# A change to a kernel

A Trainium2 kernel in raw Bass. Each change is traced through the code before it is run; then its result is given, and at the end why.

## The inputs

From the reference program:

~~~python
kernel_name = 'mk_lm_tower_d1_tok_ids768_r4_114790'
~~~

The reference program's inputs, by name, type and shape:

~~~text
x: int32 [4, 512]
L0_tok_tables: float32 [8, 4096, 24]
L0_tok_ln_scale: float32 [192]
L0_tok_ln_bias: float32 [192]
L0_attn_qkv_w: float32 [576, 192]
L0_attn_qkv_b: float32 [576]
L0_attn_proj_w: float32 [192, 192]
L0_attn_proj_b: float32 [192]
L0_ffn_gate_w: float32 [8, 192]
L0_ffn_w1: float32 [8, 192, 768]
L0_ffn_b1: float32 [8, 768]
L0_ffn_w2: float32 [8, 768, 192]
L0_ffn_b2: float32 [8, 192]
~~~

## The kernel

This version passes the check below. Parts that the changes do not touch are left out, as marked.

~~~python
from contextlib import ExitStack
import concourse.bass as bass
from concourse import mybir
F32 = mybir.dt.float32
BF16 = mybir.dt.bfloat16
I32 = mybir.dt.int32
U32 = mybir.dt.uint32
ALU = mybir.AluOpType
ACT = mybir.ActivationFunctionType
AX_X = mybir.AxisListType.X
P = 128
B, N, C = 4, 512, 192
NH, D = 12, 16
BUCKETS = 4096
CT = N // P
TILES = B * CT
KC, KW = 2, 96
GH = 4
GB = NH // GH
NG = B * GB
GC = GH * D
Q_PARTS, K_PARTS = "HMHMHL", "HHMMLH"
SD = len(Q_PARTS) * D
SLOTS = (4, 2)
UG = 2 * GH
VW = D + 1
E, HID = 8, 768
HC = HID // P
TOPK = 2
NBLK = (B * N * TOPK) // P + E - 1
# ... lines 31 to 37 stand in the diff
def schedule():
    ev = []
    def at(t, rank, kind, *args):
        ev.append((t, rank, kind, args))
    for b in range(B):
        a = GB * UG * b
        first = b == 0
        if first:
# ... lines 46 to 85 stand in the diff
EVENTS = schedule()
PSUM_KINDS = ("x_transpose", "q_proj", "k_proj", "v_proj", "max_unit", "max_row", "exp_unit", "normalise",
              "o_transpose", "proj_norm", "t_transpose", "sim_unit", "proj_out", "gate_transpose", "gate_logits")
UNIT = {ev: k for k, ev in enumerate(e for e in EVENTS if e[0] in PSUM_KINDS)}
SPLIT = {ev: k for k, ev in enumerate(e for e in EVENTS if e[0] in ("q_proj", "k_proj", "t_transpose"))}
def unit(kind, *args):
    return UNIT[(kind, args)]
def build(nc, ids, table, ln_scale, ln_bias, qkv_wt, qkv_b, proj_wt, proj_b, proj_wt_n, proj_b_n, gate_wt, w1, b1, w2, b2, out):
    ctx = ExitStack()
    with ctx:
        def sb(name, shape, dt=F32):
            return ctx.enter_context(nc.sbuf_tensor(name, shape, dt))
# ... lines 98 to 100 left out
        ident = sb("ident", [P, P])
        ids_sb = sb("ids_sb", [P, TILES], I32)
        rows_sb = sb("rows_sb", [P, TILES], I32)
        H = sb("H", [P, TILES, C])
        X = sb("X", [P, CT, C])
        X2 = sb("X2", [P, CT, C])
# ... lines 107 to 122 left out
        P1 = carve(arena1, at1, PRING * 2 * N).rearrange("p (s j n) -> p s j n", s=PRING, j=2)
        XT = carve(arena1, at1, KC * N).rearrange("p (k n) -> p k n", k=KC)
        WQKV = carve(arena1, at1, KC * 3 * C).rearrange("p (k m) -> p k m", k=KC)
        assert at1[0] <= W1B
        PART = KC * N // 2
# ... lines 128 to 135 stand in the diff
        KS = [[sb(f"KS{ps}_{i}", [SD + 2 * (ps == 0), GH, N], BF16)[:, :, :] for i in range(SLOTS[ps])] for ps in range(2)]
        assert at1[0] <= W1B
        w2_free = E * HC * C
        arena2 = sb("arena2", [P, B * CT * NH * VW + PRING * 2 * N + 2 * N])
        w2_sb = arena2[:, 0:w2_free].rearrange("p (e k d) -> p e k d", e=E, k=HC)
        at2 = [0]
        V = [carve(arena2, at2, CT * NH * VW).rearrange("p (c h w) -> p c h w", c=CT, h=NH) for _ in range(B)]
        P2 = carve(arena2, at2, PRING * 2 * N).rearrange("p (s j n) -> p s j n", s=PRING, j=2)
        ACCS = carve(arena2, at2, 2 * N).rearrange("p (s n) -> p s n", s=2)
# ... lines 145 to 151 stand in the diff
        MX = sb("MX", [P, 2, 4 * GH])
        MRH = sb("MRH", [4 * GH, 2, P], BF16)
        MRM = sb("MRM", [4 * GH, 2, P], BF16)
        rec = sb("rec", [P, CT, GH])
        x_flat, x_at = X[:, :, :].rearrange("p c d -> p (c d)"), [0]
        zeros = sb("zeros", [P, C])
        ones = sb("ones", [P, P])
        before = sb("before", [P, P])
# ... lines 160 to 178 left out
        OHR = 8
# ... lines 180 to 189 left out
        W1S = [carve(arena3, at3, KC * HID).rearrange("p (k h) -> p k h", k=KC) for _ in range(2)]
        HT = [carve(arena3, at3, HID).rearrange("p (k t) -> p k t", k=HC) for _ in range(2)]
        b2_b = carve(arena3, at3, E * C).rearrange("p (e d) -> p e d", e=E)
        XG = [T[:, i, :] for i in range(2)]
        XGT = [OT[:, :, i * P:(i + 1) * P] for i in range(2)]
        Y = [T[:, 2 + i, :] for i in range(2)]
# ... lines 196 to 206 stand in the diff
        ids_in, lnw_in, wqkv_in, pw_in, gt_in = (sem(s) for s in ("ids_in", "lnw_in", "wqkv_in", "pw_in", "gt_in"))
        ident_set, consts_set, ones_set, rows_ready = (sem(x) for x in ("ident_set", "consts_set", "ones_set", "rows_ready"))
        gathered = [sem(f"gathered{b}") for b in range(B)]
        filled = [sem(f"psum_filled{s}") for s in range(RING)]
        freed = [sem(f"psum_freed{s}") for s in range(RING)]
        hi_written, mid_written, lo_written, row_hi = (sem(x) for x in ("hi_written", "mid_written", "lo_written", "row_hi"))
# ... lines 213 to 215 left out
        qk_loaded = {x: [sem(f"{x}_loaded{s}") for s in range(SLOTS[0])] for x in "qk"}
        row_loaded = [sem(f"row_loaded{s}") for s in range(SLOTS[0])]
        sim_loaded = {x: [sem(f"sim_{x}_loaded{s}") for s in range(SLOTS[1])] for x in "qk"}
        pv_done = [sem("pv1_done"), sem("pv2_done")]
# ... lines 220 to 222 left out
        sq_done, t_ready, x2_ready = sem("sq_done"), sem("t_ready"), sem("x2_ready")
        x2_stored, h_stored = sem("x2_stored"), sem("h_stored")
# ... lines 225 to 234 left out
        def wait_filled(e, k):
            e.wait_ge(filled[k % RING], k // RING + 1)
        def wait_consumed(e, k):
            e.wait_ge(freed[k % RING], k // RING + 1)
        def part_rows(nm, g):
            return PARTS[nm][GC * (g % 2):GC * (g % 2) + GC, 0, :] if g < 2 else PARTS[nm][GC:2 * GC, 1, :]
        LOADS = 16 * len(Q_PARTS)
        def stack(eng, g, ps, dst, role, parts, done):
            for r, part in enumerate(parts):
# ... lines 244 to 257 stand in the diff
                e.wait_ge(s_, v)
        def over_blocks(eng, step):
            tail = 3
            step(0, 0)
            step(1, 1)
            with eng.Fori(1, (NBLK - tail) // 2) as pair:
# ... lines 264 to 267 left out
        with nc.Block() as block:
            @block.sync
            def _(sp):
                sp.dma_start(ids_sb[:, :].rearrange("p (b c) -> p b c", b=B),
                             ids.rearrange("b (p c) -> p b c", c=CT)).then_inc(ids_in, 16)
                sp.dma_start(scale_b[:, :], ln_scale.partition_broadcast(P)).then_inc(lnw_in, 16)
                sp.dma_start(bias_b[:, :], ln_bias.partition_broadcast(P)).then_inc(lnw_in, 16)
                sp.dma_start(WQKV[0:KW], qkv_wt.rearrange("(k p) m -> p k m", k=KC)).then_inc(wqkv_in, 16)
                sp.dma_start(WQKV[KW:KW + 1, 0, :], qkv_b.unsqueeze(0)).then_inc(wqkv_in, 16)
                sp.dma_start(PW[0:KW], proj_wt.rearrange("(k p) m -> p k m", k=KC)).then_inc(pw_in, 16)
                sp.dma_start(PW[KW:KW + 1, 0, :], proj_b.unsqueeze(0)).then_inc(pw_in, 16)
                sp.dma_start(PWN[0:KW], proj_wt_n.rearrange("(k p) m -> p k m", k=KC)).then_inc(pw_in, 16)
                sp.dma_start(PWN[KW:KW + 1, 0, :], proj_b_n.unsqueeze(0)).then_inc(pw_in, 16)
                sp.dma_start(GT[:, :, :], gate_wt.rearrange("(k p) e -> p k e", k=KC)).then_inc(gt_in, 16)
                for kind, args in EVENTS:
                    if kind == "load_qk":
                        g, = args
                        load_qk(sp, g, QS[0], "Q", Q_PARTS)
                    elif kind == "max_row":
                        g, = args
                        wait_consumed(sp, unit("max_row", g))
                        for r, m in enumerate((MRH, MRM)):
                            sp.dma_start(QS[0][g % SLOTS[0]][SD + r:SD + r + 1, :, :].rearrange("o h n -> o (h n)"),
                                         m[:, g % 2, :]).then_inc(row_loaded[g % SLOTS[0]], 16)
                    elif kind == "load_sim":
# ... lines 293 to 299 stand in the diff
                            sp.wait_ge(zeros_set, 1)
# ... lines 301 to 310 stand in the diff
                        sp.dma_start(x2_rows[rows, :].rearrange("(p c) d -> p c d", c=CT), X2[:, :, :]).then_inc(x2_stored, 16)
                        sp.dma_start(out[rows, :].rearrange("(p c) d -> p c d", c=CT),
                                     H[:, CT * b:CT * (b + 1), :]).then_inc(h_stored, 16)
                sp.wait_ge(lists_ready, 1)
                sp.dma_start(b2_b, b2.partition_broadcast(P)).then_inc(b2_in, 16)
                sp.wait_ge(scattered, 16 * NBLK)
            @block.gpsimd
            def _(pool):
                pool.memset(ident[:, :], 0.0).then_inc(pool_step, 1)
# ... lines 320 to 339 left out
                                   pattern=[[1, P]], channel_multiplier=-1)
                pool.affine_select(out=not_first[:, :, :], in_=not_first[:, :, :], compare_op=ALU.is_gt, fill=0.0, base=0,
                                   pattern=[[0, E], [1, TILES]], channel_multiplier=0).then_inc(iotas_set, 1)
                for kind, args in EVENTS:
# ... lines 344 to 350 stand in the diff
                    elif kind == "load_sim":
                        load_sim(pool, args[0], KS[1], "k", K_PARTS)
                def gather(j):
                    if j >= 2:
# ... lines 355 to 359 left out
                pool.wait_ge(x2_stored, 16 * B)
                for j in range(3):
                    gather(j)
                pool.wait_ge(h_stored, 16 * B)
                pool.wait_ge(dump_in, 16)
                for j in range(NBLK):
# ... lines 366 to 370 left out
                    pool.indirect_dma_start(out, bass.IndirectOffsetOnAxis(ap=slot_dest[:, j:j + 1], axis=0), Y[j % 2], None,
                                            compute_op=ALU.add).then_inc(scattered, 16)
            @block.scalar
            def _(act):
                for kind, args in EVENTS:
                    if kind not in PSUM_KINDS and kind not in ("pv", "mid"):
                        continue
# ... lines 378 to 389 stand in the diff
                        continue
                    k = unit(kind, *args)
# ... lines 392 to 404 stand in the diff
                                      "t_transpose": [sim_loaded["q"], sim_loaded["k"]]}[kind]
# ... lines 406 to 457 stand in the diff
                    act.wait_ge(hid_filled, j + 1)
                    wait_past(act, y_filled, j - 1)
                    act.activation(HT[i].rearrange("p k t -> p (k t)"), hid_ps[i], ACT.Gelu).then_inc(hid_done, 1)
                over_blocks(act, step)
            @block.vector
            def _(dve):
# ... lines 464 to 477 left out
                def norm_stats(mean_var, rstd, src, eps):
                    n = src.shape[1]
                    for c in range(n):
                        last = dve.bn_stats(stats[:, c, :], src[:, c, :])
                    link(last)
                    for c in range(n):
                        last = dve.bn_aggr(mean_var[:, c, :], stats[:, c, :])
                    link(last)
                    rsqrt(rstd, mean_var[:, :, 1], 0.0, eps, n)
                def norm_apply(dst, src, mean_var, rstd):
                    for c in range(src.shape[1]):
                        last = dve.tensor_scalar(dst[:, c, :], src[:, c, :], mean_var[:, c, 0:1], rstd[:, c:c + 1],
                                                 ALU.subtract, ALU.mult)
                    return last
                def layer_norm(dst, src, eps):
                    n = src.shape[1]
                    norm_stats(mv[:, 0:n, :], nt[3][:, 0:n], src, eps)
                    return norm_apply(dst, src, mv, nt[3])
# ... lines 496 to 499 left out
                for kind, args in EVENTS:
                    k = unit(kind, *args) if kind in PSUM_KINDS else None
                    if kind == "embed_norm":
                        b0, b1 = args
                        h = H[:, CT * b0:CT * b1, :]
                        for b in range(b0, b1):
                            dve.wait_ge(gathered[b], 16 * CT)
# ... lines 507 to 511 left out
                    elif kind == "attn_stats":
                        b0, b1 = args
                        tiles = slice(CT * b0, CT * b1)
                        norm_stats(mv_x[:, tiles, :], rstd_x[:, tiles], H[:, tiles, :], 1e-5)
                    elif kind == "attn_norm":
                        b, = args
                        tiles = slice(CT * b, CT * (b + 1))
# ... lines 519 to 525 stand in the diff
                                dve.memset(KS[0][n][SD:SD + 2, :, :], 1.0)
                            dve.memset(acc[0], 0.0)
                            dve.memset(acc[1], 0.0)
                            for n in range(B):
                                last = dve.memset(V[n][:, :, :, D:VW], 1.0)
                            last.then_inc(ones_set, 1)
# ... lines 532 to 596 stand in the diff
                m, r = col["m"][:, :], col["r"][:, :]
                wait_consumed(dve, unit("gate_logits", B - 1))
                dve.wait_ge(iotas_set, 1)
                link(dve.tensor_reduce(m, LG[:, :, :], AX_X, ALU.max))
                dve.tensor_tensor(a, LG[:, :, :], per_expert(m), ALU.subtract).then_inc(shifted, 1)
                dve.wait_ge(exped, 1)
                link(dve.tensor_reduce(m, bb, AX_X, ALU.add))
# ... lines 604 to 650 left out
                rows = row_f[:, :, :].rearrange("p n t -> p (n t)")
# ... lines 652 to 674 left out
                def step(j, i):
# ... lines 676 to 681 left out
                    dve.tensor_tensor(Y[i], y_ps[i], b2_b[:, bass.ds(e, 1), :].rearrange("p o d -> p (o d)"), ALU.add).then_inc(y_biased, 1)
                    dve.wait_ge(y_biased, j + 1)
                    dve.tensor_scalar(Y[i], Y[i], slot_weight[:, bass.ds(j, 1)], None, ALU.mult).then_inc(y_weighted, 1)
                dve.wait_ge(w1_in, 16 * (E + 1))
# ... lines 686 to 688 left out
                dve.wait_ge(b2_in, 16)
                over_blocks(dve, step)
            @block.tensor
            def _(pe):
# ... lines 693 to 716 stand in the diff
                        continue
                    k = unit(kind, *args)
                    s = slot(k)
# ... lines 720 to 726 stand in the diff
                        elif kind == "gate_transpose":
                            pe.wait_ge(x2_ready, b + 1)
                        elif kind == "t_transpose":
                            pe.wait_ge(t_ready, b + 1)
                        else:
# ... lines 732 to 821 stand in the diff
                pe.wait_ge(chosen, 1)
                pe.wait_ge(iotas_set, 1)
                pe.matmul(psum[:, 0, 0:P], before[:, :], chose, start=True, stop=True)
                pe.matmul(psum[:, 1, 0:P], ones[:, :], chose, start=True, stop=True).then_inc(counted, 1)
                pe.wait_ge(tags_ready, 1)
                for q in range(NQ):
                    pe.wait_ge(row_ready, q + 1)
                    last = pe.matmul(psum[:, 2, 0:2 * NBLK], oh_row[:, q % OHR, :], tag[:, q, :, :].rearrange("p s j -> p (s j)"),
                                     start=q == 0, stop=q == NQ - 1)
                    last.then_inc(row_used if q < NQ - 1 else listed, 1)
                def turn(j, i):
                    pe.wait_ge(xg_loaded[i], 8 * (j + 2 - i))
                    wait_past(pe, xgt_ready, j - 1)
                    for kc in range(KC):
                        last = pe.transpose(xgt_ps[i][:, kc, :], XG[i][:, kc * KW:(kc + 1) * KW], ident[:, :])
                    last.then_inc(xgt_filled, 1)
                def first_layer(j, i):
# ... lines 839 to 841 left out
                    for hc in range(HC):
                        for kc in range(KC):
                            rows = KW + (kc == 0)
                            last = pe.matmul(hid_ps[i][:, hc * P:(hc + 1) * P], W1S[i][0:rows, kc, hc * P:(hc + 1) * P],
                                             XGT[i][0:rows, kc, :], start=kc == 0, stop=kc == KC - 1)
                    last.then_inc(hid_filled, 1)
                def second_layer(j, i):
# ... lines 849 to 851 left out
                    for hc in range(HC):
                        last = pe.matmul(y_ps[i], HT[i][:, hc, :], w2_sb[:, bass.ds(e, 1), hc, :].rearrange("p o d -> p (o d)"),
# ... lines 854 to 867 left out
def kernel(x, L0_tok_tables, L0_tok_ln_scale, L0_tok_ln_bias, L0_attn_qkv_w, L0_attn_qkv_b, L0_attn_proj_w,
# ... lines 869 to 888 left out
    args = [nc.dram_tensor(k, a.shape, mybir.dt.from_np(a.dtype), kind="ExternalInput").ap() for k, a in arrays.items()]
# ... lines 890 to 893 left out
~~~

## The check

Each version is built for the chip and then run in the instruction-level simulator with its race detector on. The run must end, and the outputs must be finite and agree with the reference within bounds. A version can fail by a data race, a semaphore race, a deadlock, NaN or inf, wrong values, a read of memory that it has not written, or a refusal by the build. The simulator fills memory that was never written with NaN and refuses most reads of bytes that still belong to an earlier tile. The race detector takes semaphore waits and drains, with what follows from them, as order. Queue order serves between TensorE's matmuls and transposes, except in the row-tile case below; on another engine it does not order a compute instruction's write after an earlier compute instruction's read, whatever the distance. It also counts as data races, when nothing orders them, two engines on one PSUM bank and 32-partition quadrant, reads included; two matmuls from different row tiles of one tiling mode into one bank and quadrant; and two Pool instructions in which different Q7 cores both read or both write the same 16 partitions, the cores being counted from each operand's start partition. A wait on an engine's compute instruction covers its earlier compute instructions. Most reads of SBUF or PSUM bytes last written under another tensor's name are refused, padding included.

## Change 1, to the kernel above

~~~diff
--- before.py
+++ after.py
@@ -31,7 +31,7 @@
 DUMP = B * N
 QSCALE = D ** -0.5
 SIM_SCALE = 10.0
-RING = 3
+RING = 6
 PRING = 6
 RSQRT_MAGIC = 0x5F3759DF
 OFF_C, OFF_E = 11, 52
@@ -46,40 +46,47 @@
             at(-9, 0, "embed_norm", 0, 1)
             at(-3, 1, "embed_norm", 1, B)
             at(1, 1, "attn_stats", 1, B)
-        at(-8 if first else a - 17, 0, "attn_norm", b)
-        at(-7 if first else a - 15, 0, "x_transpose", b)
-        at(-6 if first else a - 14, 0, "q_proj", b)
-        at(-5 if first else a - 13, 0, "k_proj", b)
-        at(-5 if first else a - 13, 1, "mid", "q_proj", b)
-        at(-4 if first else a - 12, 0, "v_proj", b)
-        at(-4 if first else a - 12, 1, "mid", "k_proj", b)
+        at(-8 if first else a - 21, 0, "attn_norm", b)
+        for j in range(2):
+            h = j / 2
+            at(-7 + h if first else a - 17 + h, 0, "x_transpose", b, j)
+            at(-6 + h if first else a - 15 + j, 0, "q_proj", b, j)
+            at(-5 + h if first else a - 14.5 + j, 0, "k_proj", b, j)
+            at(-5 + h if first else a - 14 + j, 1, "mid", "q_proj", b, j)
+            at(-4 + h if first else a - 12.5 + j, 0, "v_proj", b, j)
+            at(-4 + h if first else a - 13.5 + j, 1, "mid", "k_proj", b, j)
         d = a + GB * UG - UG + OFF_C + UG + 3
-        at(d + 1, 6, "o_transpose", b, 0)
-        at(d + 2, 6, "proj_norm", b)
+        f = a + GB * UG - UG + OFF_E + UG + 4
+        for j in range(2):
+            h = j / 2
+            at(d + h, 6, "o_transpose", b, 0, j)
+            at(d + 1.5 + h, 6, "proj_norm", b, j)
+            at(d + 5 + h, 6, "t_transpose", b, j)
+            at(d + 6 + h, 6, "mid", "t_transpose", b, j)
+            at(f + h, 6, "o_transpose", b, 1, j)
+            at(f + 2 + h, 6, "proj_out", b, j)
+            at(f + 8.5 + h, 6, "gate_transpose", b, j)
         at(d + 4, 6, "unit_tokens", b)
-        at(d + 5, 6, "t_transpose", b)
-        at(d + 6, 6, "mid", "t_transpose", b)
-        f = a + GB * UG - UG + OFF_E + UG + 4
-        at(f + 1, 6, "o_transpose", b, 1)
-        at(f + 2, 6, "proj_out", b)
-        at(f + 5, 6, "gate_transpose", b)
-        at(f + 6, 6, "gate_logits", b)
+        at(f + 3, 6, "out_norm", b)
+        at(f + 10, 6, "gate_logits", b)
     for g in range(NG):
         a = UG * g
-        at(-3 + g % GB if g < GB else a - 7, 1, "load_qk", g)
+        at(-3 + g % GB if g < GB else a - (10 if g % GB else 8), 1, "load_qk", g)
         for q in range(UG):
-            at(a + q, 2, "max_unit", g, q)
-            at(a + OFF_C + q, 3, "exp_unit", g, q)
-            at(a + OFF_E + q, 4, "sim_unit", g, q)
+            for j in range(2):
+                at(a + q + j / 2, 2, "max_unit", g, q, j)
+                at(a + OFF_C + q + j / 2, 3, "exp_unit", g, q, j)
+                at(a + OFF_E + q + j / 2, 4, "sim_unit", g, q, j)
             at(a + OFF_E + q + 1, 0, "mask", g, q)
         at(a + UG, 5, "max_row", g)
         for u in range(2):
-            at(a + OFF_C + 5 + 4 * u, 5, "pv", g, u, 0)
-            at(a + OFF_E + 6 + 4 * u, 5, "pv", g, u, 1)
-        at(a + OFF_C + UG + 2, 5, "normalise", g, 0)
-        at(a + OFF_E + UG + 3, 5, "normalise", g, 1)
+            for j in range(2):
+                at(a + OFF_C + 4.5 + 4 * u + j / 2, 5, "pv", g, u, j, 0)
+                at(a + OFF_E + 5 + 4 * u + j / 2, 5, "pv", g, u, j, 1)
+        at(a + OFF_C + UG + 3, 5, "normalise", g, 0)
+        at(a + OFF_E + UG + 4, 5, "normalise", g, 1)
         b = g // GB
-        ready = GB * UG * b + GB * UG - UG + OFF_C + UG + 3 + 5
+        ready = GB * UG * b + GB * UG - UG + OFF_C + UG + 3 + 6
         at(max(ready + 1, a + OFF_E - 8), 7, "load_sim", g)
     ev.sort(key=lambda e: (e[0], e[1]))
     return [(kind, args) for _, _, kind, args in ev]
@@ -128,8 +135,8 @@
         arena3 = sb("arena3", [P, 9 * PART + 2 * KC * N])
         PARTS = {nm: arena3[:, i * PART:(i + 1) * PART].bitcast(BF16).rearrange("p (k n) -> p k n", k=KC)
                  for i, nm in enumerate(r + part for r in "QKT" for part in "HML")}
-        REST = [arena3[:, 9 * PART + i * KC * N:9 * PART + (i + 1) * KC * N].rearrange("p (k n) -> p k n", k=KC)
-                for i in range(2)]
+        RESTS = 2 * KC
+        REST = [arena3[:, 9 * PART + i * N:9 * PART + (i + 1) * N] for i in range(RESTS)]
         QS = [[carve(arena1, at1, GH * N // 2)[0:SD + 2].bitcast(BF16).rearrange("p (h n) -> p h n", h=GH) if i < 3
                else sb(f"QS0_{i}", [SD + 2, GH, N], BF16)[:, :, :] for i in range(SLOTS[0])],
               [sb(f"QS1_{i}", [SD, GH, N], BF16)[:, :, :] for i in range(SLOTS[1])]]
@@ -145,7 +152,6 @@
         O = [sb(f"O{ps}", [P, CT, C]) for ps in range(2)]
         OT = sb("OT", [KW + 1, KC, N])
         T = sb("T", [P, CT, C])
-        SQ = X2[:, :, :].rearrange("p (j c) d -> p j (c d)", j=2)
         PW = sb("PW", [KW + 1, KC, C])
         PWN = sb("PWN", [KW + 1, KC, C])
         GT = sb("GT", [KW, KC, E])
@@ -196,11 +202,9 @@
         psum = ctx.enter_context(nc.psum_tensor("psum", [P, 8, N], F32))
         acc = [psum[:, 6, :], psum[:, 7, :]]
         def slot(k):
-            return psum[:, 2 * (k % RING):2 * (k % RING) + 2, :]
-        def slot4(k):
-            return slot(k).rearrange("p j (c n) -> p (j c) n", c=2)
-        def slot2(k, c):
-            return slot(k)[:, c // 2, (c % 2) * C:(c % 2 + 1) * C]
+            return psum[:, k % RING, :]
+        def slot_tiles(k):
+            return psum[:, k % RING, 0:2 * C].rearrange("p (c d) -> p c d", c=2)
         hid_ps = [psum[:, 2 * i:2 * i + 2, :].rearrange("p b n -> p (b n)")[:, 0:HID] for i in range(2)]
         xgt_ps = [psum[0:KW, 4 + i, 0:KC * P].rearrange("p (k t) -> p k t", k=KC) for i in range(2)]
         y_ps = [psum[:, 6 + i, 0:C] for i in range(2)]
@@ -244,14 +248,14 @@
                 eng.dma_start(dst[g % SLOTS[ps]][r * D:(r + 1) * D, :, :].rearrange("d h n -> d (h n)"),
                               part_rows(role + part, g % GB)).then_inc(done, 16)
         def load_qk(eng, g, dst, role, parts):
-            eng.wait_ge(lo_written, SPLIT[({"Q": "q_proj", "K": "k_proj"}[role], (g // GB,))] + 1)
+            eng.wait_ge(lo_written, SPLIT[({"Q": "q_proj", "K": "k_proj"}[role], (g // GB, 1))] + 1)
             if g >= SLOTS[0]:
-                wait_filled(eng, unit("exp_unit", g - SLOTS[0], UG - 1))
+                wait_filled(eng, unit("exp_unit", g - SLOTS[0], UG - 1, 1))
             stack(eng, g, 0, dst, role, parts, qk_loaded[role.lower()][g % SLOTS[0]])
         def load_sim(eng, g, dst, side, parts):
-            eng.wait_ge(lo_written, SPLIT[("t_transpose", (g // GB,))] + 1)
+            eng.wait_ge(lo_written, SPLIT[("t_transpose", (g // GB, 1))] + 1)
             if g >= SLOTS[1]:
-                wait_filled(eng, unit("sim_unit", g - SLOTS[1], UG - 1))
+                wait_filled(eng, unit("sim_unit", g - SLOTS[1], UG - 1, 1))
             stack(eng, g, 1, dst, "T", parts, sim_loaded[side][g % SLOTS[1]])
         def wait_past(e, s_, v):
             if not isinstance(v, int) or v > 0:
@@ -293,7 +297,7 @@
                         g, = args
                         load_sim(sp, g, QS[1], "q", Q_PARTS)
                         if g == NG - 1:
-                            sp.wait_ge(pv_done[0], 2 * NG)
+                            sp.wait_ge(pv_done[0], 4 * NG)
                             for e in range(E):
                                 sp.dma_start(w1_sb[0:KW, e], w1[e].rearrange("(k p) h -> p k h", k=KC)).then_inc(w1_in, 16)
                             sp.dma_start(w1_sb[KW:KW + 1, :, 0, :], b1.unsqueeze(0)).then_inc(w1_in, 16)
@@ -301,10 +305,10 @@
                             sp.dma_start(out[DUMP:DUMP + P, :], zeros[:, :]).then_inc(dump_in, 16)
                     elif kind == "normalise" and args == (NG - 1, 1):
                         wait_filled(sp, unit("normalise", NG - 1, 1))
-                        sp.wait_ge(pv_done[0], 2 * NG)
+                        sp.wait_ge(pv_done[0], 4 * NG)
                         for e in range(E):
                             sp.dma_start(w2_sb[:, e], w2[e].rearrange("(k p) d -> p k d", p=P)).then_inc(w2_in, 16)
-                    elif kind == "proj_out":
+                    elif kind == "out_norm":
                         b, = args
                         sp.wait_ge(x2_ready, b + 1)
                         rows = slice(b * N, (b + 1) * N)
@@ -344,7 +348,8 @@
                     if kind == "mid":
                         n = SPLIT[(args[0], args[1:])]
                         pool.wait_ge(mid_written, n + 1)
-                        pool.tensor_tensor(PARTS[args[0][0].upper() + "L"], REST[n % 2], PARTS[args[0][0].upper() + "M"],
+                        part = args[0][0].upper()
+                        pool.tensor_tensor(PARTS[part + "L"][:, args[2], :], REST[n % RESTS], PARTS[part + "M"][:, args[2], :],
                                            ALU.subtract).then_inc(lo_written, 1)
                     elif kind == "load_qk":
                         load_qk(pool, args[0], KS[0], "K", K_PARTS)
@@ -378,12 +383,12 @@
                     if kind == "mid":
                         n = SPLIT[(args[0], args[1:])]
                         wait_consumed(act, unit(*args))
-                        act.activation(PARTS[args[0][0].upper() + "M"], REST[n % 2], ACT.Copy).then_inc(mid_written, 1)
+                        act.activation(PARTS[args[0][0].upper() + "M"][:, args[2], :], REST[n % RESTS], ACT.Copy).then_inc(mid_written, 1)
                         continue
                     if kind == "pv":
-                        g, u, ps = args
-                        if u == 1:
-                            act.wait_ge(pv_done[ps], 2 * g + 2)
+                        g, u, j, ps = args
+                        if (u, j) == (1, 1):
+                            act.wait_ge(pv_done[ps], 4 * g + 4)
                             if g >= 1:
                                 wait_filled(act, unit("normalise", g - 1, ps))
                             act.activation(ACCS[:, ps, :], acc[ps], ACT.Copy).then_inc(acc_saved[ps], 1)
@@ -392,13 +397,13 @@
                     done = freed[k % RING]
                     s = slot(k)
                     if kind == "x_transpose":
-                        b, = args
+                        b, j = args
                         wait_filled(act, k)
                         if b >= 1:
-                            wait_filled(act, unit("v_proj", b - 1))
-                        act.activation(XT[0:KW], s[0:KW], ACT.Copy).then_inc(done, 1)
+                            wait_filled(act, unit("v_proj", b - 1, 1))
+                        act.activation(XT[0:KW, j, :], s[0:KW], ACT.Copy).then_inc(done, 1)
                     elif kind in ("q_proj", "k_proj", "t_transpose"):
-                        b, = args
+                        b, j = args
                         wait_filled(act, k)
                         if b >= 1:
                             loaded = {"q_proj": [qk_loaded["q"]], "k_proj": [qk_loaded["k"]],
@@ -406,52 +411,47 @@
                             for side in loaded:
                                 for g in range(max(0, GB * b - len(side)), GB * b):
                                     act.wait_ge(side[g % len(side)], LOADS * (g // len(side) + 1))
-                        act.activation(PARTS[kind[0].upper() + "H"], s, ACT.Copy).then_inc(hi_written, 1)
+                        act.activation(PARTS[kind[0].upper() + "H"][:, j, :], s, ACT.Copy).then_inc(hi_written, 1)
                     elif kind == "v_proj":
-                        b, = args
+                        b, j = args
                         wait_filled(act, k)
-                        act.activation(V[b][:, :, :, 0:D],
-                                       slot4(k)[:, :, 0:C].rearrange("p c (h d) -> p c h d", d=D), ACT.Copy).then_inc(done, 1)
+                        act.activation(V[b][:, 2 * j:2 * j + 2, :, 0:D],
+                                       slot_tiles(k).rearrange("p c (h d) -> p c h d", d=D), ACT.Copy).then_inc(done, 1)
                     elif kind == "max_row":
                         g, = args
                         wait_filled(act, k)
                         if g >= 2:
                             act.wait_ge(row_loaded[(g - 2) % SLOTS[0]], 32 * ((g - 2) // SLOTS[0] + 1))
-                        act.activation(MRH[:, g % 2, :], s[0:4 * GH, 0, 0:P], ACT.Copy, scale=-1.0).then_inc(row_hi, 1)
+                        act.activation(MRH[:, g % 2, :], s[0:4 * GH, 0:P], ACT.Copy, scale=-1.0).then_inc(row_hi, 1)
                     elif kind in ("exp_unit", "sim_unit"):
-                        g, q = args
+                        g, q, j = args
                         c = UG * g + q
                         ps = int(kind == "sim_unit")
                         wait_filled(act, k)
                         if c >= PRING:
-                            act.wait_ge(pv_done[ps], (c - PRING) // GH + 1)
-                        act.activation((P1, P2)[ps][:, c % PRING, :, :], s, ACT.Exp,
+                            act.wait_ge(pv_done[ps], 2 * ((c - PRING) // GH) + 2)
+                        act.activation((P1, P2)[ps][:, c % PRING, j, :], s, ACT.Exp,
                                        scale=(QSCALE, SIM_SCALE)[ps]).then_inc(done, 1)
-                    elif kind == "o_transpose":
-                        b, ps = args
+                    elif kind in ("o_transpose", "gate_transpose"):
                         wait_filled(act, k)
-                        if (b, ps) != (0, 0):
-                            prev = [unit("proj_norm", b)] if ps else []
-                            prev += [unit("proj_out", b - 1)] if b else []
-                            prev += [unit("proj_norm", b + 1)] if ps and b + 1 < B and unit("proj_norm", b + 1) < k else []
-                            prev = [p for p in prev if p < k]
-                            for p in prev:
-                                wait_filled(act, p)
-                        act.activation(OT[0:KW], s[0:KW], ACT.Copy).then_inc(done, 1)
+                        for reader, j in (("proj_norm", 1), ("proj_out", 1)):
+                            before_k = [unit(reader, n, j) for n in range(B) if unit(reader, n, j) < k]
+                            if before_k:
+                                wait_filled(act, max(before_k))
+                        before_k = [unit("gate_logits", n) for n in range(B) if unit("gate_logits", n) < k]
+                        if before_k:
+                            wait_filled(act, max(before_k))
+                        act.activation(OT[0:KW, args[-1], :], s[0:KW], ACT.Copy).then_inc(done, 1)
                     elif kind == "proj_norm":
                         wait_filled(act, k)
-                        b, = args
+                        b, j = args
                         if b >= 1:
-                            wait_filled(act, unit("t_transpose", b - 1))
+                            wait_filled(act, unit("t_transpose", b - 1, 1))
                         if b >= 2:
                             act.wait_ge(x2_stored, 16 * (b - 1))
-                            wait_filled(act, unit("gate_transpose", b - 2))
-                        flat = slot(k)[:, :, 0:2 * C]
-                        act.activation(SQ, flat, ACT.Square).then_inc(sq_done, 1)
-                        act.activation(T[:, :, :].rearrange("p (j c) d -> p j (c d)", j=2), flat, ACT.Copy).then_inc(done, 1)
-                    elif kind == "gate_transpose":
-                        wait_filled(act, k)
-                        act.activation(OT[0:KW], s[0:KW], ACT.Copy).then_inc(done, 1)
+                            wait_filled(act, unit("gate_transpose", b - 2, 1))
+                        act.activation(X2[:, 2 * j:2 * j + 2, :], slot_tiles(k), ACT.Square).then_inc(sq_done, 1)
+                        act.activation(T[:, 2 * j:2 * j + 2, :], slot_tiles(k), ACT.Copy).then_inc(done, 1)
                 act.wait_ge(shifted, 1)
                 act.activation(rt["b"][:, :, :], rt["a"][:, :, :], ACT.Exp).then_inc(exped, 1)
                 def step(j, i):
@@ -519,7 +519,7 @@
                         if b == 0:
                             norm_stats(mv_x[:, tiles, :], rstd_x[:, tiles], H[:, tiles, :], 1e-5)
                         else:
-                            wait_filled(dve, unit("x_transpose", b - 1))
+                            wait_filled(dve, unit("x_transpose", b - 1, 1))
                         norm_apply(X, H[:, tiles, :], mv_x[:, tiles, :], rstd_x[:, tiles]).then_inc(x_ready, 1)
                         if b == 0:
                             for n in range(SLOTS[0]):
@@ -532,65 +532,70 @@
                     elif kind in ("q_proj", "k_proj", "t_transpose"):
                         n = SPLIT[(kind, args)]
                         dve.wait_ge(hi_written, n + 1)
-                        if n >= 2:
-                            dve.wait_ge(lo_written, n - 1)
-                        dve.tensor_tensor(REST[n % 2], slot(k), PARTS[kind[0].upper() + "H"], ALU.subtract).then_inc(freed[k % RING], 1)
+                        if n >= RESTS:
+                            dve.wait_ge(lo_written, n - RESTS + 1)
+                        dve.tensor_tensor(REST[n % RESTS], slot(k), PARTS[kind[0].upper() + "H"][:, args[1], :], ALU.subtract).then_inc(freed[k % RING], 1)
                     elif kind == "max_unit":
-                        g, q = args
+                        g, q, j = args
                         i, u = q % GH, q // GH
-                        if q == 0 and g >= 2:
+                        if q == 0 and j == 0 and g >= 2:
                             wait_filled(dve, unit("max_row", g - 2))
                         wait_filled(dve, k)
-                        dve.tensor_reduce(MX[:, g % 2, 4 * i + 2 * u:4 * i + 2 * u + 2], slot(k), AX_X, ALU.max
+                        dve.tensor_reduce(MX[:, g % 2, 4 * i + 2 * u + j:4 * i + 2 * u + j + 1], slot(k), AX_X, ALU.max
                                           ).then_inc(freed[k % RING], 1)
                     elif kind == "max_row":
                         g, = args
                         dve.wait_ge(row_hi, g + 1)
-                        dve.scalar_tensor_tensor(MRM[:, g % 2, :], slot(k)[0:4 * GH, 0, 0:P], -1.0,
+                        dve.scalar_tensor_tensor(MRM[:, g % 2, :], slot(k)[0:4 * GH, 0:P], -1.0,
                                                  MRH[:, g % 2, :], ALU.mult, ALU.subtract
                                                  ).then_inc(freed[k % RING], 1)
                     elif kind == "mask":
                         g, q = args
-                        wait_consumed(dve, unit("sim_unit", g, q))
+                        wait_consumed(dve, unit("sim_unit", g, q, 0))
+                        wait_consumed(dve, unit("sim_unit", g, q, 1))
                         p = P2[:, (UG * g + q) % PRING, :, :]
                         dve.scalar_tensor_tensor(p, p, 1.0, p, ALU.is_ge, ALU.mult).then_inc(masked, 1)
                     elif kind == "normalise":
                         g, ps = args
                         wait_filled(dve, k)
-                        v = slot(k)[:, 0, :].rearrange("p (c h w) -> p c h w", c=CT, h=GH)
+                        v = slot(k).rearrange("p (c h w) -> p c h w", c=CT, h=GH)
                         link(dve.reciprocal(rec[:, :, :], v[:, :, :, D]))
                         if g % GB == 0:
                             if g >= GB:
-                                wait_filled(dve, unit("o_transpose", g // GB - 1, ps))
+                                wait_filled(dve, unit("o_transpose", g // GB - 1, ps, 1))
                         o = O[ps][:, :, (g % GB) * GH * D:(g % GB + 1) * GH * D].rearrange("p c (h d) -> p c h d", d=D)
                         dve.tensor_tensor(o, v[:, :, :, 0:D], rec[:, :, :].unsqueeze(3).to_broadcast([P, CT, GH, D]),
                                           ALU.mult).then_inc(freed[k % RING], 1)
                     elif kind == "unit_tokens":
                         b, = args
-                        dve.wait_ge(sq_done, b + 1)
+                        dve.wait_ge(sq_done, 2 * (b + 1))
                         ss = nt[3][:, 0:CT * NH]
                         squares = X2[:, :, :].rearrange("p c (g d h) -> p (c g) d h", g=GB, h=GH)
                         link(dve.tensor_reduce(ss, squares.rearrange("p x d h -> p x h d"), AX_X, ALU.add))
                         rsqrt(ss, ss, 1e-24, 0.0, CT * NH)
-                        wait_consumed(dve, unit("proj_norm", b))
+                        wait_consumed(dve, unit("proj_norm", b, 0))
+                        wait_consumed(dve, unit("proj_norm", b, 1))
                         tiles = T[:, :, :].rearrange("p c (g d h) -> p (c g) d h", g=GB, h=GH)
                         dve.tensor_tensor(tiles, tiles, ss.rearrange("p (x h) -> p x h", h=GH).unsqueeze(2).to_broadcast(
                             [P, CT * GB, D, GH]), ALU.mult).then_inc(t_ready, 1)
                     elif kind == "proj_out":
+                        b, j = args
+                        h = H[:, CT * b + 2 * j:CT * b + 2 * j + 2, :]
+                        wait_filled(dve, k)
+                        dve.tensor_tensor(h, slot_tiles(k), h, ALU.add).then_inc(freed[k % RING], 1)
+                    elif kind == "out_norm":
                         b, = args
-                        h = H[:, CT * b:CT * (b + 1), :]
-                        wait_filled(dve, k)
+                        for j in range(2):
+                            wait_consumed(dve, unit("proj_out", b, j))
                         if b >= 1:
                             dve.wait_ge(x2_stored, 16 * b)
-                            wait_filled(dve, unit("gate_transpose", b - 1))
-                        dve.tensor_tensor(h, slot4(k)[:, :, 0:C], h, ALU.add).then_inc(freed[k % RING], 1)
-                        wait_consumed(dve, k)
-                        layer_norm(X2, h, 1e-5).then_inc(x2_ready, 1)
+                            wait_filled(dve, unit("gate_transpose", b - 1, 1))
+                        layer_norm(X2, H[:, CT * b:CT * (b + 1), :], 1e-5).then_inc(x2_ready, 1)
                     elif kind == "gate_logits":
                         b, = args
                         wait_filled(dve, k)
                         dve.tensor_copy(LG[:, CT * b:CT * (b + 1), :],
-                                        slot(k)[:, 0, 0:CT * E].rearrange("p (c e) -> p c e", e=E)).then_inc(freed[k % RING], 1)
+                                        slot(k)[:, 0:CT * E].rearrange("p (c e) -> p c e", e=E)).then_inc(freed[k % RING], 1)
                 def per_expert(v):
                     return v.unsqueeze(2).to_broadcast([P, TILES, E])
                 a, bb, prob = rt["a"][:, :, :], rt["b"][:, :, :], rt["prob"][:, :, :]
@@ -693,24 +698,23 @@
                 pe.wait_ge(ident_set, 1)
                 for kind, args in EVENTS:
                     if kind == "pv":
-                        if args == (0, 0, 0):
+                        if args == (0, 0, 0, 0):
                             pe.wait_ge(ones_set, 1)
-                        g, u, ps = args
+                        g, u, j, ps = args
                         b = g // GB
                         if ps == 0:
                             for q in range(GH * u, GH * u + GH):
-                                wait_consumed(pe, unit("exp_unit", g, q))
-                            wait_consumed(pe, unit("v_proj", b))
+                                wait_consumed(pe, unit("exp_unit", g, q, j))
+                            wait_consumed(pe, unit("v_proj", b, u))
                         else:
                             pe.wait_ge(masked, UG * g + GH * (u + 1))
-                        if u == 0 and g >= 1:
+                        if u == 0 and j == 0 and g >= 1:
                             pe.wait_ge(acc_saved[ps], g)
-                        for j in range(2):
-                            for i in range(GH):
-                                c = UG * g + GH * u + i
-                                last = pe.matmul(acc[ps][32 * i:32 * i + VW, :], V[b][:, 2 * u + j, GH * (g % GB) + i, :],
-                                                 (P1, P2)[ps][:, c % PRING, j, :], start=(u == 0 and j == 0),
-                                                 stop=(u == 1 and j == 1))
+                        for i in range(GH):
+                            c = UG * g + GH * u + i
+                            last = pe.matmul(acc[ps][32 * i:32 * i + VW, :], V[b][:, 2 * u + j, GH * (g % GB) + i, :],
+                                             (P1, P2)[ps][:, c % PRING, j, :], start=(u == 0 and j == 0),
+                                             stop=(u == 1 and j == 1))
                         last.then_inc(pv_done[ps], 1)
                         continue
                     if kind not in PSUM_KINDS:
@@ -720,7 +724,7 @@
                     if k >= RING:
                         wait_consumed(pe, k - RING)
                     if kind in ("x_transpose", "t_transpose", "o_transpose", "gate_transpose"):
-                        b = args[0]
+                        b, kc = args[0], args[-1]
                         src = O[args[1]] if kind == "o_transpose" else {"x_transpose": X, "t_transpose": T, "gate_transpose": X2}[kind]
                         if kind == "x_transpose":
                             pe.wait_ge(x_ready, b + 1)
@@ -732,90 +736,83 @@
                             for g in range(GB * b, GB * b + GB):
                                 wait_consumed(pe, unit("normalise", g, args[1]))
                         width, stride = (2 * GC, GC) if kind == "t_transpose" else (KW, KW)
+                        for c in range(CT):
+                            last = pe.transpose(s[0:width, c * P:(c + 1) * P], src[:, c, kc * stride:kc * stride + width],
+                                                ident[:, :])
+                    elif kind in ("q_proj", "k_proj"):
+                        b, m = args
+                        m0 = C * (kind == "k_proj") + m * GC
                         for kc in range(KC):
-                            for c in range(CT):
-                                last = pe.transpose(s[0:width, kc, c * P:(c + 1) * P], src[:, c, kc * stride:kc * stride + width],
-                                                    ident[:, :])
-                    elif kind in ("q_proj", "k_proj"):
-                        b, = args
-                        m0 = C * (kind == "k_proj")
-                        wait_consumed(pe, unit("x_transpose", b))
+                            wait_consumed(pe, unit("x_transpose", b, kc))
                         if b == 0:
                             pe.wait_ge(wqkv_in, 32)
                             pe.wait_ge(consts_set, 1)
-                        for m in range(KC):
+                        for kc in range(KC):
+                            rows = KW + (kc == 0)
+                            last = pe.matmul(s, WQKV[0:rows, kc, m0:m0 + 2 * GC], XT[0:rows, kc, :], start=kc == 0, stop=kc == KC - 1)
+                    elif kind == "v_proj":
+                        b, j = args
+                        for kc in range(KC):
+                            wait_consumed(pe, unit("x_transpose", b, kc))
+                        for c in range(2):
                             for kc in range(KC):
                                 rows = KW + (kc == 0)
-                                last = pe.matmul(s[:, m, :], WQKV[0:rows, kc, m0 + m * GC:m0 + m * GC + 2 * GC],
-                                                 XT[0:rows, kc, :], start=kc == 0, stop=kc == KC - 1)
-                    elif kind == "v_proj":
-                        b, = args
-                        wait_consumed(pe, unit("x_transpose", b))
-                        for c in range(CT):
-                            for kc in range(KC):
-                                rows = KW + (kc == 0)
-                                last = pe.matmul(slot4(k)[:, c, 0:C], XT[0:rows, kc, c * P:(c + 1) * P],
+                                last = pe.matmul(slot_tiles(k)[:, c, :], XT[0:rows, kc, (2 * j + c) * P:(2 * j + c + 1) * P],
                                                  WQKV[0:rows, kc, 2 * C:3 * C], start=kc == 0, stop=kc == KC - 1)
                     elif kind == "max_unit":
-                        g, q = args
-                        i, u, sl = q % GH, q // GH, g % SLOTS[0]
-                        if q == 0:
+                        g, q, j = args
+                        i, c, sl = q % GH, 2 * (q // GH) + j, g % SLOTS[0]
+                        if (q, j) == (0, 0):
                             for side in "qk":
                                 pe.wait_ge(qk_loaded[side][sl], LOADS * (g // SLOTS[0] + 1))
-                        for j in range(2):
-                            c = 2 * u + j
-                            last = pe.matmul(s[:, j, :], QS[0][sl][0:SD, i, c * P:(c + 1) * P], KS[0][sl][0:SD, i, :],
-                                             start=True, stop=True)
+                        last = pe.matmul(s, QS[0][sl][0:SD, i, c * P:(c + 1) * P], KS[0][sl][0:SD, i, :], start=True, stop=True)
                     elif kind == "exp_unit":
-                        g, q = args
-                        i, u, sl = q % GH, q // GH, g % SLOTS[0]
-                        if (g, q) == (0, 0):
+                        g, q, j = args
+                        i, c, sl = q % GH, 2 * (q // GH) + j, g % SLOTS[0]
+                        if (g, q, j) == (0, 0, 0):
                             pe.wait_ge(ones_set, 1)
-                        if q == 0:
+                        if (q, j) == (0, 0):
                             pe.wait_ge(row_loaded[sl], 32 * (g // SLOTS[0] + 1))
-                        for j in range(2):
-                            c = 2 * u + j
-                            last = pe.matmul(s[:, j, :], KS[0][sl][:, i, c * P:(c + 1) * P], QS[0][sl][:, i, :],
-                                             start=True, stop=True)
+                        last = pe.matmul(s, KS[0][sl][:, i, c * P:(c + 1) * P], QS[0][sl][:, i, :], start=True, stop=True)
                     elif kind == "sim_unit":
-                        g, q = args
-                        i, u, sl = q % GH, q // GH, g % SLOTS[1]
-                        if q == 0:
+                        g, q, j = args
+                        i, c, sl = q % GH, 2 * (q // GH) + j, g % SLOTS[1]
+                        if (q, j) == (0, 0):
                             for side in "qk":
                                 pe.wait_ge(sim_loaded[side][sl], LOADS * (g // SLOTS[1] + 1))
-                        for j in range(2):
-                            c = 2 * u + j
-                            last = pe.matmul(s[:, j, :], QS[1][sl][:, i, c * P:(c + 1) * P], KS[1][sl][:, i, :], start=True, stop=True)
+                        last = pe.matmul(s, QS[1][sl][:, i, c * P:(c + 1) * P], KS[1][sl][:, i, :], start=True, stop=True)
                     elif kind == "max_row":
                         g, = args
-                        pe.wait_ge(freed[unit("max_unit", g, UG - 1) % RING], unit("max_unit", g, UG - 1) // RING + 1)
-                        wait_consumed(pe, unit("max_unit", g, UG - 2))
-                        last = pe.transpose(s[0:4 * GH, 0, 0:P], MX[:, g % 2, :], ident[:, :])
+                        for q in range(UG - 2, UG):
+                            for j in range(2):
+                                wait_consumed(pe, unit("max_unit", g, q, j))
+                        last = pe.transpose(s[0:4 * GH, 0:P], MX[:, g % 2, :], ident[:, :])
                     elif kind == "normalise":
                         g, ps = args
                         pe.wait_ge(acc_saved[ps], g + 1)
                         for c in range(CT):
-                            last = pe.transpose(s[:, 0, c * P:(c + 1) * P], ACCS[:, ps, c * P:(c + 1) * P], ident[:, :])
+                            last = pe.transpose(s[:, c * P:(c + 1) * P], ACCS[:, ps, c * P:(c + 1) * P], ident[:, :])
                     elif kind in ("proj_norm", "proj_out"):
-                        b, = args
+                        b, j = args
                         norm = kind == "proj_norm"
-                        wait_consumed(pe, unit("o_transpose", b, int(not norm)))
+                        for kc in range(KC):
+                            wait_consumed(pe, unit("o_transpose", b, int(not norm), kc))
                         if b == 0:
                             pe.wait_ge(pw_in, 64)
-                        for c in range(CT):
+                        for c in range(2):
                             for kc in range(KC):
                                 rows = KW + (kc == 0)
-                                last = pe.matmul(slot2(k, c) if norm else slot4(k)[:, c, 0:C], OT[0:rows, kc, c * P:(c + 1) * P],
-                                                 (PWN if norm else PW)[0:rows, kc, :],
-                                                 start=kc == 0, stop=kc == KC - 1)
+                                last = pe.matmul(slot_tiles(k)[:, c, :], OT[0:rows, kc, (2 * j + c) * P:(2 * j + c + 1) * P],
+                                                 (PWN if norm else PW)[0:rows, kc, :], start=kc == 0, stop=kc == KC - 1)
                     elif kind == "gate_logits":
                         b, = args
-                        wait_consumed(pe, unit("gate_transpose", b))
+                        for kc in range(KC):
+                            wait_consumed(pe, unit("gate_transpose", b, kc))
                         if b == 0:
                             pe.wait_ge(gt_in, 16)
                         for c in range(CT):
                             for kc in range(KC):
-                                last = pe.matmul(s[:, 0, c * E:(c + 1) * E], OT[0:KW, kc, c * P:(c + 1) * P], GT[:, kc, :],
+                                last = pe.matmul(s[:, c * E:(c + 1) * E], OT[0:KW, kc, c * P:(c + 1) * P], GT[:, kc, :],
                                                  start=kc == 0, stop=kc == KC - 1)
                     last.then_inc(filled[k % RING], 1)
                 chose = rt["b"][:, :, :].rearrange("p t e -> p (t e)")
~~~

### Trace

1. The diff, hunk by hunk.
   - `RING` goes from 3 to 6: six slots, each with its own `filled`/`freed` semaphore.
   - `schedule()`: most PSUM units split into j = 0, 1, half a step apart. New event `out_norm`. New times for x/q/k/v, `proj_norm`, `gate_transpose`, `pv`, `normalise`, `load_qk`.
   - `REST` becomes four [P, N] buffers. `SQ` is removed.
   - `slot(k)` is one bank, `psum[:, k % 6, :]`; `slot_tiles` takes 384 columns of it.
   - `load_qk`/`load_sim`: waits name the j = 1 half.
   - SP: `pv_done[0]` target 2·NG becomes 4·NG; stores move to `out_norm`.
   - Pool and ACT `mid`: per half of PARTS. ACT, DVE and PE bodies are rewritten per half.

2. Banks and columns. Ring slots 0 to 5 are banks 0 to 5; `acc` keeps banks 6 and 7. `slot_tiles` puts two 192-column fp32 groups in one bank (384 ≤ 512). The groups run one after the other, c = 0 with both kc, then c = 1. The Trainium skill's PSUM page says `first_mm` clears a whole bank's bits and not its data, so the finished c = 0 group keeps its sums. Closed.

3. Ring counts. Do `freed` increments stay one per unit? `x_transpose`, `v_proj`, `exp_unit`, `sim_unit`, `o_transpose`, `gate_transpose` and `proj_norm` increment once on ACT. `q_proj`, `k_proj`, `t_transpose`, `max_unit`, `max_row`, `normalise`, `proj_out` and `gate_logits` increment once on DVE. Unit k + 6 is filled only after unit k is consumed, so one slot's increments from the two engines are ordered. Closed.

4. SPLIT order against `mid` order. For b ≥ 1, `q_proj` is at a−15, a−14 and `k_proj` at a−14.5, a−13.5: q0, k0, q1, k1. Their mids are at a−14, a−13.5, a−13, a−12.5: the same order. For b = 0 both are q0, q1, k0, k1. `t_transpose` b is at 24b+43, 43.5, clear of the next projections at 24b+33 to 34.5 (b+2). REST: `dve.wait_ge(lo_written, n - RESTS + 1)` with n = 4 waits for 1, so part 0 is subtracted. Closed.

5. P1/P2 reuse. There are four `pv` per g, two per (g, u). `2 * ((c - PRING) // GH) + 2` at c = 6 is 2, both halves of (0, 0). That pv pair is at 15.5 and 16; `exp_unit` c = 6 is at 17. For sim, the pair is at 57 and 57.5 and c = 6 is at 58. The last trip, c = 95, waits for 2·22+2 = 46 of 48, and those pv events precede it. Closed.

6. V halves. `wait_consumed(pe, unit("v_proj", b, u))` covers tiles 2u and 2u+1, the tiles `V[b][:, 2 * u + j]` reads. `mask` waits for both sim halves at 52+q and 52.5+q, and is itself at 53+q. Closed.

7. Does every wait name an event earlier in the common order? UG = 8, GB = 3, a = 24b.
   - `load_qk` g (g ≥ 4, at 8g−10 or 8g−8) waits for `exp_unit` g−4 at 8g−13.5: earlier.
   - `load_sim` g is at 8g+44 or later; `sim_unit` g−2 ends at 8g+43.5: earlier.
   - `x_transpose` b waits for `v_proj` (b−1, 1), about a−35.5 for b ≥ 2: earlier.
   - `out_norm` b waits for `gate_transpose` b−1, about 19 steps back: earlier.
   - `o_transpose` filters by `< k`, so its waits only look back.

8. One more is `proj_norm` on ACT: `if b >= 2: ... wait_filled(act, unit("gate_transpose", b - 2, 1))`, with no filter by order. Is that unit earlier?
   - d = 24b + 24 − 8 + 11 + 8 + 3 = 24b + 38, so `at(d + 1.5 + h)` gives 24b+39.5 and 24b+40. For b = 2 these are 87.5 and 88.
   - f = 24b + 24 − 8 + 52 + 8 + 4 = 24b + 80, so `at(f + 8.5 + h)` gives 24b+88.5 and 24b+89. For b = 0 these are 88.5 and 89.
   - `proj_norm` (2, 0) at 87.5 therefore precedes `gate_transpose` (0, 1) at 89.
   - Before the change the times were 24·2+40 = 88 and 85, so the wait looked back. Moving the gate from f+5 to f+8.5 turned it forward.

9. Can PE run ahead far enough to satisfy the forward wait? Let `proj_norm` (2, 0) be unit k. PE units after it at t = 88 are `max_unit` (11, 0, 0), `exp_unit` (9, 5, 0), `sim_unit` (4, 4, 0), `normalise` (3, 1) (24+52+12), `max_row` 10 (8·10+8), then `proj_norm` (2, 1).
   - The last of these is k+6, the same slot as k, and `wait_consumed(pe, k - RING)` makes PE wait until unit k is freed.
   - Unit k is freed by the ACT Copy into T, which sits behind ACT's wait for `gate_transpose` (0, 1).
   - That transpose comes after the 88.5 units too, well beyond k+6, and is issued in order on the PE queue.
   - So ACT waits for PE, and PE waits for ACT's free of slot k % 6.

10. Could another increment satisfy ACT's wait? The target is `filled[k' % 6] >= k' // 6 + 1`. Each slot's `filled` rises once per unit in PE order, so only unit k' itself reaches it. Nothing else frees slot k: DVE and Pool add nothing to `freed` for a `proj_norm` unit. PE might stall even sooner on a unit that ACT consumes, but it cannot pass k+6. The cycle holds on every schedule.

11. Other places. The X2 hazard that this wait guards (squares of batch 2 over X2 of batch 0) is never reached. `x2_stored >= 16` for b = 2 comes from `out_norm` 0 at 83, earlier than 87.5. New operands are legal: Pool's subtract touches only SBUF; ACT and DVE read PSUM with at most one PSUM tensor input. REST keeps its total size.

12. Weighing. Slots, counts and halves are consistent up to t = 87.5. There ACT waits for a transpose that the PE queue places behind a unit needing ACT's own release. The forecast is a circular wait at batch 2, certain on every schedule, ahead of any output.

Verdict before the run: it deadlocks (chance of passing: 3 in 100).

### Result

The version deadlocked.

~~~text
DeadlockException: Deadlock detected!
simulate(): machine quiescent with 11 timeline(s) still parked — deadlock:
  Core 0: PE waits for DVE, DVE waits for ACT, ACT waits for PE.
  The program has branches, so an instruction said to be still to come may never run.
  Core 0: PE is stuck at I-6311 (EventSemaphore, just before kernel.py:805): psum_freed0 (Sem119) is 79 and must be >= 80. DVE I-3543 (TensorReduce, kernel.py:544) would add 1, but comes 8 instructions after I-3529, where DVE is stuck; 36 more instructions would add to it.
  Core 0: DVE is stuck at I-3529 (TensorScalarPtr, kernel.py:549): row_hi (Sem128) is 10 and must be >= 11. ACT I-1917 (Activation, kernel.py:425) would add 1, but comes 7 instructions after I-1907, where ACT is stuck; 1 more instruction would add to it.
  Core 0: ACT is stuck at I-1907 (Activation, kernel.py:453): psum_filled2 (Sem115) is 80 and must be >= 82. PE I-6319 (Matmult, kernel.py:776) would add 1, but comes 6 instructions after I-6311, where PE is stuck; 35 more instructions
~~~

## Trying a fix

Steps 8 to 10 found it: PE's `psum_freed0` >= 80 at line 805 is unit 480, `proj_norm` (2, 1), needing 474; ACT's `psum_filled2` >= 82 is unit 488, `gate_transpose` (0, 1). DVE's `row_hi` >= 11 waits behind ACT. The gate, with its logits, must precede batch b+2.

~~~diff
--- before.py
+++ after.py
@@ -66,8 +66,8 @@
             at(f + h, 6, "o_transpose", b, 1, j)
             at(f + 2 + h, 6, "proj_out", b, j)
-            at(f + 8.5 + h, 6, "gate_transpose", b, j)
+            at(f + 4.5 + h, 6, "gate_transpose", b, j)
         at(d + 4, 6, "unit_tokens", b)
         at(f + 3, 6, "out_norm", b)
-        at(f + 10, 6, "gate_logits", b)
+        at(f + 5.5, 6, "gate_logits", b)
     for g in range(NG):
         a = UG * g
~~~

The gate transposes move to 24b+84.5 and 24b+85, after `out_norm` at 24b+83, and `gate_logits` to 24b+85.5. All precede `o_transpose` (b+2, 0) at 24b+86, which overwrites OT, and `proj_norm` (b+2, 0) at 24b+87.5, so that wait looks back. Increments per unit and space stay the same. The main risk is a race or wrong values in the later part, which the deadlock hid. Chance of passing: 84 in 100.

The patched version passed the check.

The run confirms that the circular wait is gone and that no fault hidden behind it fails the check; the patched version was not run on a chip. The patch cures the fault: the waits stay and the gate is issued early enough. It gives up the later gate slot, so `gate_transpose` (b, 0) stands 1.5 steps behind `out_norm`, not 5.5, while the split halves stay. No run tested either of the two moves alone.

## Why change 1 failed

The rule is from the code: an in-order queue cannot wait for a unit that lies past its own unreleased slot. Before the change the event order protected the wait, because the gate of batch b−2 came ahead of `proj_norm` b. The Trainium skill's PSUM page makes ACT strict FIFO and has matmuls start in program order, so a chip would hang too; not run.

The trace in hindsight. Steps 8 and 9 decided it, with the right lines and times. Step 7 is slightly false: `gate_transpose` b−1 is "about 19 steps back"; 24b+83 minus 24b+65 is 18 for the half waited on, and the wait still looks back. The first result settles step 9's "well beyond k+6": the gate half is k+14, and PE did stop at k+6. The DVE leg of the message was not named as stuck, but it hangs on the same ACT wait. Step 12's "ahead of any output" is false: at `out_norm` 0 (83) SP already sends batch 0's rows of `H` to `out`, right behind the X2 store whose `x2_stored` ACT had passed; the verdict does not rest on it. No verdict step rested on left-out lines. The patched version bears the cause out, since moving only the gate events removed the deadlock.

To carry over. When a change re-times a shared event schedule or splits its units, recompute for every wait on another unit whether that unit still comes earlier, or else lies within the ring's depth with nothing ahead of it on the producer's queue that needs the waiting queue, with the batch numbers put in; a wait without an order filter can turn forward.
